# A change to a kernel

A Trainium2 kernel in raw Bass. Each change is traced through the code before it is run; then its result is given, and at the end why.

## The inputs

From the reference program:

~~~python
kernel_name = 'mk_prb_d1_jaxref_r4_2d5e0e'
~~~

The reference program's inputs, by name, type and shape:

~~~text
L0_attn_x: float32 [2, 2048, 512]
L0_attn_Wq: float32 [16, 32, 32]
L0_attn_Wdkv: float32 [16, 128, 32]
L0_attn_Wuk: float32 [16, 128, 32]
L0_attn_Wuv: float32 [16, 128, 32]
L0_attn_ln_g: float32 [16, 128]
L0_attn_ln_b: float32 [16, 128]
L0_attn_Wo_h: float32 [16, 32, 32]
L0_attn_Wo: float32 [512, 512]
L0_attn_bo: float32 [512]
L0_ffn_gate_w: float32 [512, 8]
L0_ffn_gate_b: float32 [8]
L0_ffn_expert_w: float32 [8, 512, 512]
L0_ffn_expert_b: float32 [8, 512]
~~~

## The kernel

This version passes the check below. Parts that the changes do not touch are left out, as marked.

~~~python
import concourse.bass as bass
from concourse import mybir
from contextlib import ExitStack
def layer_kernel(nc, x, Wq, Wdkv, Wuk, Wuv, ln_g, ln_b, Wo_h, Wo, bo,
                 gate_w, gate_b, expert_w, expert_b, out):
    f32, f16, u32, i32 = mybir.dt.float32, mybir.dt.float16, mybir.dt.uint32, mybir.dt.int32
    ALU, ACT, AX = mybir.AluOpType, mybir.ActivationFunctionType, mybir.AxisListType.X
    ds = bass.ds
    B, S, E = x.shape
    H, L, HD = Wdkv.shape
    NE = gate_w.shape[1]
    P = 128
    KB = E // P
    HK = P // HD
    CH = 512
    CT = CH // P
    NC = S // CH
    ST = S // P
    BH = B * H
    V1 = HD + 1
    SCALE = 1.0 / float(L) ** 0.5
    WS = 256.0
    TOP = 2
    NT = B * ST
# ... lines 25 to 27 left out
    FAR = 32768.0
    EPS = 1e-5
# ... lines 30 to 36 stand in the diff
    with ctx:
        def sb(name, shape, dt):
            return ctx.enter_context(nc.sbuf_tensor(name, shape, dt))
        def sem(name):
            return ctx.enter_context(nc.semaphore(name))
        arena1 = sb("arena1", [P, 16384], f32)
        arena2 = sb("arena2", [P, 10304], f32)
        w_hi = sb("w_hi", [P, NE, KB * E], f16)
        w_lo = sb("w_lo", [P, NE, KB * E], f16)
        eb_bc = sb("eb_bc", [P, NE, E], f32)
        comb = sb("comb", [P, KB, E], f32)
        bo_bc = sb("bo_bc", [P, E], f32)
        bv_bc = sb("bv_bc", [P, E], f32)
# ... lines 50 to 59 stand in the diff
        ws_col = sb("ws_col", [P, 1], f32)
        deny = sb("deny", [P, P], f16)
        later = sb("later", [P, 2, 2 * P], f16)
        iota = sb("iota", [P, PT], f32)
        chosen = sb("chosen", [P, TOP, NT, NE], f16)
# ... lines 65 to 72 left out
        def carve(arena):
            at = [0]
            def take(n, dt=f32):
                w = n if dt == f32 else n // 2
                a = arena[:, at[0]:at[0] + w]
                at[0] += w
                assert at[0] <= arena.shape[1], at[0]
                return a if dt == f32 else a.bitcast(dt)
            return take
# ... lines 82 to 89 left out
        b_t = t0(H)
        center = t0(P)
        bdo = t0(KB * P).rearrange("p (k c) -> p k c", k=KB)
# ... lines 93 to 114 stand in the diff
        rs4 = sb("rs4", [P, CT], f32)
        lg = sb("lg", [P, CT, NE], f32)
# ... lines 117 to 138 left out
        r_int2 = tR(NT * TOP).bitcast(i32)
        r_f = tR(NT * TOP)
        r_exp = tR(PT)
# ... lines 142 to 148 stand in the diff
        y_sb = [tD(E) for _ in range(2)]
        ids = tD(PT).bitcast(u32)
        tC = carve(arena2)
# ... lines 152 to 156 left out
        y_g = [[tC(E) for _ in range(TOP)] for _ in range(B)]
        junk = bv_bc[:, :].rearrange("p (r c) -> p r c", r=CT)
        PS = ctx.enter_context(nc.psum_tensor("PS", [P, 8, CH], f32))
# ... lines 160 to 168 stand in the diff
            "xc_in0 xc_in1 o_done otp_ps otc_done proj_ps cure_done yg_in0 yg_in1 acc_done out_done0 out_done1 dveE"
        ).split()}
        def linker(engine, semaphore, base=0):
            n = [0]
            def link(ins):
                n[0] += 1
                ins.then_inc(semaphore, 1)
                engine.wait_ge(semaphore, count(base + n[0]))
            return link, n
        START = 4
        FROM_ZERO = ("id_zero", "id_done", "ids_in", "xg_in0", "xg_in1", "yg_in0", "yg_in1")
        def count(n):
            return n + START
# ... lines 182 to 187 stand in the diff
        k_v = k_dram.rearrange("z (b k r) s -> z b r k s", b=B, k=KB)
        v_v = v_dram.rearrange("(b h) r j f -> b r h (j f)", b=B)
        xn_v = xn_dram.rearrange("(b g p) d -> b p g d", b=B, p=P)
# ... lines 191 to 198 stand in the diff
                d0 = CT * c
                if c == 0:
                    own = [(c, 0, (CH, CH), CH, True), (c, 2, (2 * P, P), 2 * P, True)]
# ... lines 202 to 226 left out
        def _(sp):
            start(sp, 0)
            sp.dma_start(wdkv.rearrange("p (h d) -> p h d", h=H), Wdkv.rearrange("h l d -> l h d")).then_inc(s["w_in"], 16)
            sp.dma_start(wuk.rearrange("p (h d) -> p h d", h=H), Wuk.rearrange("h l d -> l h d")).then_inc(s["w_in"], 16)
            sp.dma_start(wuv.rearrange("p (h d) -> p h d", h=H), Wuv.rearrange("h l d -> l h d")).then_inc(s["w_in"], 16)
            sp.dma_start(wo_raw, Wo.rearrange("(n p) c -> p n c", p=P)).then_inc(s["w_in"], 16)
            sp.wait_ge(s["zeroed"], count(1))
            for j in range(HK):
                r = slice(HD * j, HD * (j + 1))
# ... lines 236 to 267 stand in the diff
                for u in range(2):
                    sp.wait_ge(s["pv_done"], count(NU * (it * 2 + u + 1)))
                    load_head(it * 2 + u + 2, u)
            with sp.Fori(0, PT // 2) as i:
                for u in range(2):
                    sp.wait_ge(s["y_done"], count(i * 2 + u + 1))
# ... lines 274 to 284 left out
        def _(pool):
            g = nc.gpsimd
            start(pool, 1)
            link, _n = linker(pool, s["pool_link"])
# ... lines 289 to 292 left out
            g.memset(deny[:], 0.0)
            link(g.memset(eps[:], EPS))
# ... lines 295 to 303 stand in the diff
            g.iota(token_id[:], [[P, NT]], base=0, channel_multiplier=1)
# ... lines 305 to 313 stand in the diff
            g.affine_select(out=center, in_=center, compare_op=ALU.not_equal, fill=1.0 - 1.0 / L, base=0,
                            pattern=[[-1, P]], channel_multiplier=1)
            g.affine_select(out=tri[:], in_=tri[:], compare_op=ALU.is_ge, fill=LOWEST, base=0,
                            pattern=[[-1, P]], channel_multiplier=1)
# ... lines 318 to 340 stand in the diff
            with pool.Fori(0, NT) as i:
                g.tensor_copy(cur[:, 0:TOP], place_at[:, :, ds(i, 1)].rearrange("p k o -> p (k o)"))
                g.tensor_copy(cur_id[:, 0:1], token_id[:, ds(i, 1)])
                g.drain()
# ... lines 345 to 372 left out
        def _(act):
# ... lines 374 to 379 left out
            act.dma_start(gb_bc[:], gate_b.partition_broadcast(P)).then_inc(s["g_in"], 16)
            act.dma_start(bo_bc[:], bo.partition_broadcast(P)).then_inc(s["g_in"], 16)
            act.dma_start(eb_bc[:], expert_b.partition_broadcast(P)).then_inc(s["g_in"], 16)
            for k in range(KB):
                act.wait_ge(s["wot_ps"], count(k + 1))
                a.activation(wo_t[:, k, :], PS[:, k, :], ACT.Copy).then_inc(s["wot_done"], 1)
# ... lines 386 to 413 stand in the diff
                             ACT.Copy).then_inc(s["m_done"], 1)
            def heads(it, more):
                for kk in range(2 * NU + PV_LAG):
                    if kk < 2 * NU:
# ... lines 418 to 421 left out
                        a.activation(probs[kk % 4][:, 0:off + wb], z[:, 0:off + wb], ACT.Exp,
                                     scale=SCALE).then_inc(s["exp_done"], 1)
# ... lines 424 to 472 left out
        def _(dve):
            v = nc.vector
            start(dve, 3)
            link, n0 = linker(dve, s["dve0"])
            dve.wait_ge(s["g_in"], count(96))
            dve.wait_ge(s["w_in"], count(64))
            def per_head(t):
                return t.rearrange("p (h d) -> p h d", h=H)
            for w, r in ((wuk, gwuk), (wuv, gwuv)):
# ... lines 482 to 535 stand in the diff
                    v.drain()
                    for t in range(CT):
                        v.max_index(idx8[:, t, :], top8[:, t, :], lg[:, t, :])
# ... lines 539 to 569 stand in the diff
            v.memset(r_exp, 0.0)
            v.tensor_tensor(r_m16.rearrange("p (g e) -> p g e", e=NE), chosen[:, 0], chosen[:, 1], ALU.add).then_inc(s["counted"], 1)
# ... lines 572 to 574 left out
            v.tensor_copy(r_tot.rearrange(eg, e=NE), PS[:, 1, 0:NT * NE].rearrange("p (g e) -> p e g", e=NE)).then_inc(s["cnt_done"], 1)
            dve.wait_ge(s["cnt_done"], count(1))
            for e in range(NE):
                c = slice(e * NT, (e + 1) * NT)
                last = v.tensor_tensor_scan(r_incl[:, c], r_ones, r_tot[:, c], 0.0, ALU.mult, ALU.add)
# ... lines 580 to 649 left out
                piece(0, n)
            with dve.Fori(0, BH // 2 - 1) as it:
# ... lines 652 to 660 stand in the diff
                    if u == 0 or more:
                        lo(n + 1, 1 - u)
                    e = dve.value_load(expert_of[0:1, ds(n, 1)], min_val=0, max_val=NE - 1)
                    dve.wait_ge(s["z_ps"], count(n + 1))
# ... lines 665 to 685 left out
        def _(pe):
# ... lines 687 to 706 left out
            for k in range(KB):
                for n in range(4):
                    last = t.transpose(PS[:, k, n * P:(n + 1) * P], wo_raw[:, n, k * P:(k + 1) * P], ident[:])
                last.then_inc(s["wot_ps"], 1)
            pe.wait_ge(s["wqo_in"], count(16 * 2 * HK))
            for k in range(KB):
                pe.wait_ge(s["wot_done"], count(k + 1))
# ... lines 714 to 761 stand in the diff
            t.matmul(PS[:, 1, 0:NT * NE], ones16, r_m16, start=True, stop=True).then_inc(s["cnt_ps"], 1)
# ... lines 763 to 777 left out
            def heads(it, more):
                made = 0
                rows = 0
                for kk in range(2 * NU + PV_LAG + 1):
# ... lines 782 to 831 left out
                    if tk >= 0 and tk % NU in LAST:
# ... lines 833 to 836 left out
                        for r in range(CT):
                            W_ = 2 * HD + V1
# ... lines 839 to 849 left out
            heads(BH // 2 - 1, False)
# ... lines 851 to 859 stand in the diff
                    n = i * 2 + u
# ... lines 861 to 866 stand in the diff
                    for q, (k, x_, w) in enumerate(terms):
                        last = t.matmul(PS[:, u, :], x_[u][:, k, :], w[:, ds(e, 1), k * E:(k + 1) * E].rearrange("p e c -> p (e c)"),
                                        start=q == 0, stop=q == len(terms) - 1)
                    last.then_inc(s["z_ps"], 1)
# ... lines 871 to 913 left out
~~~

## The check

Each version is built for the chip and then run in the instruction-level simulator with its race detector on. The run must end, and the outputs must be finite and agree with the reference within bounds. A version can fail by a data race, a semaphore race, a deadlock, NaN or inf, wrong values, a read of memory that it has not written, or a refusal by the build. The simulator fills memory that was never written with NaN and refuses most reads of bytes that still belong to an earlier tile.

## Change 1, to the kernel above

~~~diff
--- before.py
+++ after.py
@@ -30,7 +30,7 @@
     q_dram = nc.dram_tensor("q_pieces", (2, BH * HD, S), f16, kind="Internal").ap()
     k_dram = nc.dram_tensor("k_pieces", (2, BH * HD, S), f16, kind="Internal").ap()
     v_dram = nc.dram_tensor("v_rows", (BH, P, ST, V1), f32, kind="Internal").ap()
-    xn_dram = nc.dram_tensor("xn_rows", (NT * P, E), f32, kind="Internal").ap()
+    xn_dram = nc.dram_tensor("xn_rows", (NT * P, 2 * E), f16, kind="Internal").ap()
     id_dram = nc.dram_tensor("token_of_place", (P * PT, 1), u32, kind="Internal").ap()
     y_dram = nc.dram_tensor("expert_rows", (PT * P, E), f32, kind="Internal").ap()
     ctx = ExitStack()
@@ -50,10 +50,8 @@
         ident = sb("ident", [P, P], f32)
         ident16 = sb("ident16", [P, P], f16)
         tri = sb("tri", [P, P], f32)
-        head_of = sb("head_of", [P, KB, H], f32)
-        of_head = sb("of_head", [H, KB * P], f32)
         bk = sb("bk", [P, KB], f32)
-        gw_hl = sb("gw_hl", [P, 2, KB, NE], f16)
+        gw_hl = sb("gw_hl", [P, KB, 2, NE], f16)
         gw_raw = sb("gw_raw", [P, KB, NE], f32)
         gb_bc = sb("gb_bc", [P, NE], f32)
         eps = sb("eps", [P, 1], f32)
@@ -93,22 +91,20 @@
         wo_raw = t0(4 * E).rearrange("p (n c) -> p n c", n=4)
         wo_t = t0(KB * E).rearrange("p (k c) -> p k c", k=KB)
         tA = carve(arena2)
-        xhl = tA(CT * KB * 2 * P, f16).rearrange("p (t k z c) -> p t k z c", t=CT, k=KB, z=2)
         q_hi, q_lo, k_hi, k_lo = (tA(KB * CH, f16).rearrange("p (k s) -> p k s", k=KB) for _ in range(4))
-        v_st = tA(CT * H * V1).rearrange("p (h t f) -> p h t f", t=CT, h=H)
-        stage = tA(KB * E)
-        tA = carve(arena1)
-        tA(6 * CT * E)
-        bdq, bdk, bdg, bdv = (tA(KB * P).rearrange("p (k c) -> p k c", k=KB) for _ in range(4))
-        small = tA(CH)
-        sd_buf = tA(CH)[0:H, :]
+        v_st = [tA(CT * H * V1).rearrange("p (h t f) -> p h t f", t=CT, h=H) for _ in range(2)]
+        stage = [tA(E) for _ in range(2)]
         tA = carve(arena1)
         x_in = [tA(CT * E).rearrange("p (t c) -> p t c", t=CT) for _ in range(2)]
         xn = tA(CT * E).rearrange("p (t c) -> p t c", t=CT)
-        x_t = tA(KB * CH).rearrange("p (k s) -> p k s", k=KB)
-        prod = tA(KB * CH).rearrange("p (k s) -> p k s", k=KB)
-        xr = tA(KB * CH).rearrange("p (k s) -> p k s", k=KB)
-        rs_row = small[0:H, 0:CH]
+        x16 = tA(CT * 2 * E, f16).rearrange("p (t z c) -> p t z c", t=CT, z=2)
+        xT = [tA(2 * KB * P, f16).rearrange("p (z k c) -> p z k c", z=2, k=KB) for _ in range(2)]
+        xr = [tA(E) for _ in range(2)]
+        xrT = [tA(KB * P).rearrange("p (k c) -> p k c", k=KB) for _ in range(2)]
+        prod = tA(E)
+        bdq_hl, bdg_hl = (tA(2 * KB * P, f16).rearrange("p (z k c) -> p z k c", z=2, k=KB) for _ in range(2))
+        bdq, bdk, bdg, bdv = (tA(KB * P).rearrange("p (k c) -> p k c", k=KB) for _ in range(4))
+        var, sd, rs = ([sb(f"{name}{u}", [P, H], f32) for u in range(2)] for name in ("var", "sd", "rs"))
         stats = sb("stats", [P, CT, 6], f32)
         mv = sb("mv", [P, CT, 2], f32)
         sd4 = sb("sd4", [P, CT], f32)
@@ -142,7 +138,7 @@
         r_ones = tR(NT)
         ones16 = tR(P, f16)
         tD = carve(arena2)
-        x_g = [tD(E) for _ in range(2)]
+        x_g = [tD(2 * E, f16) for _ in range(2)]
         xg_hi = [tD(E, f16).rearrange("p (k c) -> p k c", k=KB) for _ in range(2)]
         xg_lo = [tD(E, f16).rearrange("p (k c) -> p k c", k=KB) for _ in range(2)]
         z_sb = [tD(E) for _ in range(2)]
@@ -160,9 +156,9 @@
         s = {n: sem(n) for n in (
             "w_in wqo_in g_in zeroed consts wc_ps wc_done gw_done fold_ps fold_done bk_ps bk_done bv_ps bv_done "
             "wot_ps wot_done comb_ps comb_done gates_done dve0 "
-            "x_in0 x_in1 stage_in stage_free pool_link sd4_done xn_done tp_ps xt_done xh_done xl_done y_ps prod_done "
-            "var_ps sd_done rs_done rb_ps xr_done q_ps qh_done ql_done k_ps kh_done kl_done vv_ps v_done lg_ps lg_done "
-            "stored xn_st dveA mv_done "
+            "bd_done x_in0 x_in1 stage_in0 stage_in1 stage_free pool_link mv_done sd4_done xn_done xh_done xl_done tp_ps "
+            "xt_done y_ps q_ps g_ps prod_done var_done sd_done rs_done xr_done tr2_ps xrt_done qh_done ql_done "
+            "k_ps kh_done kl_done vv_ps v_done lg_done dveA x_out0 x_out1 q_out0 q_out1 k_out0 k_out1 v_out0 v_out1 "
             "ld0 ld1 b_zero s1_ps s1_done mx_done m_ps m_done s2_ps exp_done pv_done ot_done tr_ps norm_done dveB "
             "counted cnt_ps cnt_done placed dveR id_zero id_done ids_in cur_done xg_in0 xg_in1 gt_ps gh_done gl_done "
             "z_ps z_done y_done y_st0 y_st1 "
@@ -182,6 +178,12 @@
         def start(engine, part):
             for semaphore in [s[name] for name in s if name not in FROM_ZERO][part::5]:
                 engine.sem_inc(semaphore, START)
+        def wait_stored(engine):
+            for h in range(2):
+                engine.wait_ge(s[f"q_out{h}"], count(16 * 2 * B * NC))
+                engine.wait_ge(s[f"k_out{h}"], count(16 * 2 * B * NC))
+                engine.wait_ge(s[f"x_out{h}"], count(16 * B * NC))
+                engine.wait_ge(s[f"v_out{h}"], count(16 * NC))
         block = ctx.enter_context(nc.Block())
         x_v = x.rearrange("b (g p) d -> b p g d", p=P)
         q_v = q_dram.rearrange("z (b k r) s -> z b r k s", b=B, k=KB)
@@ -191,8 +193,24 @@
         ew_v = expert_w.rearrange("e (k p) o -> p e k o", p=P)
         out_v = out.rearrange("b (t p) d -> b t p d", p=P)
         xc_v = x.rearrange("b (t p) d -> b t p d", p=P)
-        STORES_A = 5
-        A_LINKS = 2
+        A_LINKS = 3
+        PER_IT = B * CT
+        def ahead_tile(i, p, o, more):
+            q = p + o
+            if q < 0 or (q >= PER_IT and not more):
+                return None
+            ii = i + q // PER_IT
+            q %= PER_IT
+            return ii * PER_IT + q, q // CT, q % CT, ii
+        def run_tiles(engine, step):
+            for p in range(-ROWS_AHEAD, 0):
+                step(0, p, True)
+            with engine.Fori(0, NC - 1) as i:
+                for p in range(PER_IT):
+                    step(i, p, True)
+            for p in range(PER_IT):
+                step(NC - 1, p, False)
+        QUERIES_AHEAD, TURN_AHEAD, ROWS_AHEAD = 1, 2, 3
         def head_units():
             units = []
             for c in range(NC):
@@ -236,32 +254,57 @@
                 sp.dma_start(bdq[r, :, r], Wq.rearrange("(k j) i o -> j i k o", j=HK)[j]).then_inc(s["wqo_in"], 16)
                 sp.dma_start(bdo[r, :, r], Wo_h.rearrange("(k j) e d -> j e k d", j=HK)[j]).then_inc(s["wqo_in"], 16)
             sp.wait_ge(s["comb_done"], count(KB))
-            with sp.Fori(0, NC) as i:
-                for u in range(B):
-                    n = i * B + u
-                    sp.wait_ge(s["xn_done"], count(n * CT))
-                    sp.dma_start(x_in[u], x_v[u][:, ds(i * CT, CT), :]).then_inc(s[f"x_in{u}"], 16)
-                    sp.wait_ge(s["stage_free"], count(n))
-                    sp.dma_start(stage.rearrange("p (k o) -> p k o", k=KB),
-                                 ew_v[:, ds(n, 1), :, :].rearrange("p e k o -> p (e k) o")).then_inc(s["stage_in"], 16)
-                    sp.wait_ge(s["xn_done"], count((n + 1) * CT))
-                    sp.dma_start(xn_v[u][:, ds(i * CT, CT), :], xn).then_inc(s["xn_st"], 16)
-                    sp.wait_ge(s["ql_done"], count((n + 1) * KB))
+            for u in range(B):
+                sp.dma_start(x_in[u], x_v[u][:, 0:CT, :]).then_inc(s[f"x_in{u}"], 16)
+            def step(i, p, more):
+                at = ahead_tile(i, p, 1, more)
+                if at:
+                    n, u, tl, ii = at
+                    sp.wait_ge(s["stage_free"], count(n - 1))
+                    sp.dma_start(stage[tl % 2], ew_v[:, ds(ii * B + u, 1), tl, :].rearrange("p e o -> p (e o)")
+                                 ).then_inc(s[f"stage_in{tl % 2}"], 16)
+                at = ahead_tile(i, p, ROWS_AHEAD, more)
+                if at and at[2] == CT - 1:
+                    n, u, tl, ii = at
+                    if more and not (isinstance(ii, int) and ii == NC - 1):
+                        sp.wait_ge(s["xn_done"], count(n + 1))
+                        sp.dma_start(x_in[u], x_v[u][:, ds((ii + 1) * CT, CT), :]).then_inc(s[f"x_in{u}"], 16)
+                at = ahead_tile(i, p, 0, more)
+                if at and at[2] % 2:
+                    n, u, tl, ii = at
+                    h = tl // 2
+                    sp.wait_ge(s["kl_done"], count(n + 1))
+                    for z, a in enumerate((k_hi, k_lo)):
+                        sp.dma_start(k_v[z][u][:, :, ds(ii * CH + h * 2 * P, 2 * P)],
+                                     a[:, :, h * 2 * P:(h + 1) * 2 * P]).then_inc(s[f"k_out{h}"], 16)
+                    if tl == CT - 1:
+                        sp.wait_ge(s["v_done"], count(n + 1))
+                        sp.dma_start(v_v[u][:, :, ds(ii * (CT * V1), CT * V1)],
+                                     v_st[u].rearrange("p h t f -> p h (t f)")).then_inc(s[f"v_out{u}"], 16)
+                at = ahead_tile(i, p, ROWS_AHEAD, more)
+                if at and at[2] % 2:
+                    n, u, tl, ii = at
+                    h = tl // 2
+                    sp.wait_ge(s["xl_done"], count(n + 1))
+                    sp.dma_start(xn_v[u][:, ds(ii * CT + h * 2, 2), :],
+                                 x16[:, h * 2:h * 2 + 2].rearrange("p t z c -> p t (z c)")).then_inc(s[f"x_out{h}"], 16)
+                at = ahead_tile(i, p, QUERIES_AHEAD, more)
+                if at and at[2] % 2:
+                    n, u, tl, ii = at
+                    h = tl // 2
+                    sp.wait_ge(s["ql_done"], count(n + 1))
                     for z, a in enumerate((q_hi, q_lo)):
-                        sp.dma_start(q_v[z][u][:, :, ds(i * CH, CH)], a).then_inc(s["stored"], 16)
-                    sp.wait_ge(s["kl_done"], count((n + 1) * KB))
-                    for z, a in enumerate((k_hi, k_lo)):
-                        sp.dma_start(k_v[z][u][:, :, ds(i * CH, CH)], a).then_inc(s["stored"], 16)
-                    sp.wait_ge(s["v_done"], count((n + 1) * KB))
-                    sp.dma_start(v_v[u][:, :, ds(i * (CT * V1), CT * V1)], v_st.rearrange("p h t f -> p h (t f)")).then_inc(s["stored"], 16)
-            sp.wait_ge(s["stored"], count(16 * STORES_A * B * NC))
+                        sp.dma_start(q_v[z][u][:, :, ds(ii * CH + h * 2 * P, 2 * P)],
+                                     a[:, :, h * 2 * P:(h + 1) * 2 * P]).then_inc(s[f"q_out{h}"], 16)
+            run_tiles(sp, step)
+            wait_stored(sp)
             def load_head(bh, u):
                 for st, dram, order in ((q_st[u], q_dram, (0, 0, 1)), (k_st[u], k_dram, (0, 1, 0))):
                     for g, z in enumerate(order):
                         sp.dma_start(st[HD * g:HD * (g + 1), :], dram[z][ds(bh * HD, HD), :]).then_inc(s[f"ld{u}"], 16)
                 sp.dma_start(v_sb[u], v_dram[ds(bh, 1), :, :, :].rearrange("o r j f -> (o r) j f")).then_inc(s[f"ld{u}"], 16)
             sp.wait_ge(s["b_zero"], count(1))
-            sp.wait_ge(s["stage_free"], count(B * NC))
+            sp.wait_ge(s["stage_free"], count(NT))
             load_head(0, 0)
             load_head(1, 1)
             with sp.Fori(0, BH // 2 - 1) as it:
@@ -295,9 +338,7 @@
             g.memset(ident[:], 0.0)
             g.memset(ident16[:], 0.0)
             g.memset(center, -1.0 / L)
-            g.memset(tri[:], 0.0)
-            g.memset(head_of[:], 0.0)
-            link(g.memset(of_head[:], 1.0))
+            link(g.memset(tri[:], 0.0))
             g.sem_inc(s["zeroed"], 1)
             g.iota(iota[:], [[1, PT]], base=0, channel_multiplier=0, allow_small_or_imprecise_dtypes=True)
             g.memset(upper[:], 1.0)
@@ -305,9 +346,6 @@
             link(g.memset(zero_ids[:], 0))
             g.affine_select(out=upper[:], in_=upper[:], compare_op=ALU.is_gt, fill=0.0, base=0,
                             pattern=[[1, P]], channel_multiplier=-1)
-            for k in range(KB):
-                for j in range(HK):
-                    link(g.memset(head_of[HD * j:HD * (j + 1), k, k * HK + j:k * HK + j + 1], 1.0 / L))
             for m in (ident, ident16):
                 g.affine_select(out=m[:], in_=m[:], compare_op=ALU.not_equal, fill=1.0, base=0,
                                 pattern=[[-1, P]], channel_multiplier=1)
@@ -318,23 +356,30 @@
             g.affine_select(out=deny[:], in_=deny[:], compare_op=ALU.not_equal, fill=FAR, base=0,
                             pattern=[[-1, P]], channel_multiplier=1)
             g.affine_select(out=later[:], in_=later[:], compare_op=ALU.is_ge, fill=-FAR, base=0,
-                            pattern=[[-P, 2], [1, 2 * P]], channel_multiplier=-1)
-            link(g.affine_select(out=of_head[:], in_=of_head[:], compare_op=ALU.is_ge, fill=0.0, base=0,
-                                 pattern=[[1, KB * P]], channel_multiplier=-HD))
-            g.affine_select(out=of_head[:], in_=of_head[:], compare_op=ALU.is_ge, fill=0.0, base=HD - 1,
-                            pattern=[[-1, KB * P]], channel_multiplier=HD).then_inc(s["consts"], 1)
+                            pattern=[[-P, 2], [1, 2 * P]], channel_multiplier=-1).then_inc(s["consts"], 1)
             base = _n[0]
-            with pool.Fori(0, NC) as i:
-                for u in range(B):
-                    n = i * B + u
+            def step(i, p, more):
+                at = ahead_tile(i, p, QUERIES_AHEAD, more)
+                if at:
+                    n, u, tl, ii = at
+                    pool.wait_ge(s["rs_done"], count(n + 1))
+                    pool.wait_ge(s["tr2_ps"], count(n - 1))
+                    g.tensor_tensor(xr[tl % 2].rearrange("p (h d) -> p h d", h=H), xn[:, tl, :].rearrange("p (h d) -> p h d", h=H),
+                                    rs[tl % 2][:].unsqueeze(2).to_broadcast([P, H, HD]), ALU.mult).then_inc(s["xr_done"], 1)
+                at = ahead_tile(i, p, 0, more)
+                if at:
+                    n, u, tl, ii = at
                     lnk, cnt = linker(pool, s["pool_link"], n * 2 + base)
-                    pool.wait_ge(s["stage_in"], count((n + 1) * 16))
-                    lnk(g.tensor_tensor(stage, stage, ws_col[:].to_broadcast([P, KB * E]), ALU.mult))
-                    hi = w_hi[:, ds(n, 1), :].rearrange("p e c -> p (e c)")
-                    lo = w_lo[:, ds(n, 1), :].rearrange("p e c -> p (e c)")
-                    lnk(g.tensor_copy(hi, stage))
-                    g.tensor_tensor(lo, stage, hi, ALU.subtract).then_inc(s["stage_free"], 1)
+                    w = stage[tl % 2]
+                    pool.wait_ge(s[f"stage_in{tl % 2}"], count((ii * (PER_IT // 2) + u * (CT // 2) + tl // 2 + 1) * 16))
+                    lnk(g.tensor_tensor(w, w, ws_col[:].to_broadcast([P, E]), ALU.mult))
+                    hi = w_hi[:, ds(ii * B + u, 1), tl * E:(tl + 1) * E].rearrange("p e c -> p (e c)")
+                    lo = w_lo[:, ds(ii * B + u, 1), tl * E:(tl + 1) * E].rearrange("p e c -> p (e c)")
+                    lnk(g.tensor_copy(hi, w))
+                    g.tensor_tensor(lo, w, hi, ALU.subtract).then_inc(s["stage_free"], 1)
                     assert cnt[0] == 2
+            assert CT == KB
+            run_tiles(pool, step)
             pool.dma_start(id_dram.rearrange("(p t) o -> p (t o)", p=P), zero_ids[:]).then_inc(s["id_zero"], 16)
             pool.wait_ge(s["id_zero"], 16)
             pool.wait_ge(s["placed"], count(1))
@@ -386,28 +431,54 @@
             for k in range(KB):
                 act.wait_ge(s["comb_ps"], count(k + 1))
                 a.activation(comb[:, k, :], PS[:, 4 + k, :], ACT.Copy).then_inc(s["comb_done"], 1)
-            with act.Fori(0, NC) as i:
-                for u in range(B):
-                    n = i * B + u
-                    act.wait_ge(s["mv_done"], count(n + 1))
-                    a.activation(sd4[:], mv[:, :, 1], ACT.Sqrt, bias=eps[:]).then_inc(s["sd4_done"], 1)
-                    act.wait_ge(s["xr_done"], count(n * KB))
+            def spread(chunk):
+                act.wait_ge(s["mv_done"], count(chunk + 1))
+                a.activation(sd4[:], mv[:, :, 1], ACT.Sqrt, bias=eps[:]).then_inc(s["sd4_done"], 1)
+            def step(i, p, more):
+                at = ahead_tile(i, p, 0, more)
+                if at:
+                    n, u, tl, ii = at
+                    act.wait_ge(s["tr2_ps"], count(n + 1))
+                    act.wait_ge(s["vv_ps"], count(n - 1))
+                    a.activation(xrT[tl % 2].rearrange("p k c -> p (k c)"), PS[:, 4, :], ACT.Copy).then_inc(s["xrt_done"], 1)
+                at = ahead_tile(i, p, ROWS_AHEAD, more)
+                if at:
+                    n, u, tl, ii = at
+                    act.wait_ge(s["xn_done"], count(n + 1))
+                    act.wait_ge(s["tp_ps"], count(n - CT + 1))
+                    act.wait_ge(s[f"x_out{tl // 2}"], count((ii * B + u) * 16))
+                    a.activation(x16[:, tl, 0], xn[:, tl], ACT.Copy).then_inc(s["xh_done"], 1)
+                at = ahead_tile(i, p, QUERIES_AHEAD, more)
+                if at:
+                    n, u, tl, ii = at
+                    act.wait_ge(s["q_ps"], count(n + 1))
+                    act.wait_ge(s[f"q_out{tl // 2}"], count((ii * B + u) * 32))
+                    a.activation(q_hi[:, :, tl * P:(tl + 1) * P], PS[:, 1, :].rearrange("p (k c) -> p k c", k=KB), ACT.Copy,
+                                 scale=1.0 / WS).then_inc(s["qh_done"], 1)
+                    act.wait_ge(s["var_done"], count(n + 1))
+                    act.wait_ge(s["rs_done"], count(n - 1))
+                    a.activation(sd[tl % 2][:], var[tl % 2][:], ACT.Sqrt, bias=eps[:], scale=1.0 / WS).then_inc(s["sd_done"], 1)
+                at = ahead_tile(i, p, TURN_AHEAD, more)
+                if at:
+                    n, u, tl, ii = at
+                    act.wait_ge(s["tp_ps"], count(n + 1))
+                    act.wait_ge(s["g_ps"], count(n - 1))
+                    a.activation(xT[tl % 2].rearrange("p z k c -> p (z k c)"), PS[:, 2:4, :].rearrange("p z c -> p (z c)"),
+                                 ACT.Copy).then_inc(s["xt_done"], 1)
+                at = ahead_tile(i, p, 0, more)
+                if at:
+                    n, u, tl, ii = at
+                    act.wait_ge(s["k_ps"], count(n + 1))
+                    act.wait_ge(s[f"k_out{tl // 2}"], count((ii * B + u) * 32))
                     for k in range(KB):
-                        act.wait_ge(s["tp_ps"], count(n * KB + k + 1))
-                        a.activation(x_t[:, k, :], PS[:, k, :], ACT.Copy).then_inc(s["xt_done"], 1)
-                    for k in range(KB):
-                        act.wait_ge(s["xt_done"], count(n * KB + k + 1))
-                        a.activation(xhl[:, :, k, 0, :], x_t[:, k, :].rearrange("p (t c) -> p t c", t=CT),
-                                     ACT.Copy).then_inc(s["xh_done"], 1)
-                    act.wait_ge(s["stored"], count(n * 16 * STORES_A))
-                    for k in range(KB):
-                        act.wait_ge(s["q_ps"], count(n * KB + k + 1))
-                        a.activation(q_hi[:, k, :], PS[:, k, :], ACT.Copy).then_inc(s["qh_done"], 1)
-                    act.wait_ge(s["var_ps"], count(n + 1))
-                    a.activation(sd_buf, PS[0:H, 4, :], ACT.Sqrt, bias=eps[0:H, :]).then_inc(s["sd_done"], 1)
-                    for k in range(KB):
-                        act.wait_ge(s["k_ps"], count(n * KB + k + 1))
-                        a.activation(k_hi[:, k, :], PS[:, k, :], ACT.Identity, bias=bk[:, k:k + 1]).then_inc(s["kh_done"], 1)
+                        last = a.activation(k_hi[:, k, tl * P:(tl + 1) * P], PS[:, 5, k * P:(k + 1) * P], ACT.Identity,
+                                            bias=bk[:, k:k + 1])
+                    last.then_inc(s["kh_done"], 1)
+                at = ahead_tile(i, p, ROWS_AHEAD + 1, more)
+                if at and at[2] == 0:
+                    spread(at[3] * B + at[1])
+            spread(0)
+            run_tiles(act, step)
             def max_row(sh, w, c):
                 act.wait_ge(s["m_ps"], count(sh * NC + c + 1))
                 a.activation(q_st[w][3 * HD:3 * HD + 1, c * CH:(c + 1) * CH], PS[3 * HD:3 * HD + 1, 7, :],
@@ -482,54 +553,93 @@
                 last = v.tensor_tensor(per_head(r), per_head(w), g_t.unsqueeze(2).to_broadcast([P, H, HD]), ALU.mult)
             last.then_inc(s["gw_done"], 1)
             link(v.tensor_scalar(gw_raw[:], gw_raw[:], WS, None, ALU.mult))
-            link(v.tensor_copy(gw_hl[:, 0], gw_raw[:]))
-            v.tensor_tensor(gw_hl[:, 1], gw_raw[:], gw_hl[:, 0], ALU.subtract).then_inc(s["gates_done"], 1)
+            link(v.tensor_copy(gw_hl[:, :, 0], gw_raw[:]))
+            v.tensor_tensor(gw_hl[:, :, 1], gw_raw[:], gw_hl[:, :, 0], ALU.subtract).then_inc(s["gates_done"], 1)
             dve.wait_ge(s["wc_ps"], count(1))
             v.tensor_copy(wc, PS[:, 0, :]).then_inc(s["wc_done"], 1)
             dve.wait_ge(s["fold_ps"], count(1))
-            for b, bd in ((1, bdk), (2, bdg), (3, bdv)):
+            for b, bd, scale in ((1, bdk, 1.0), (2, bdg, WS / L), (3, bdv, 1.0)):
                 for j in range(HK):
                     r = slice(HD * j, HD * (j + 1))
-                    last = v.tensor_copy(bd[r, :, r], PS[r, b, 0:P].rearrange("p (k c) -> p k c", k=KB))
+                    v.tensor_scalar(bd[r, :, r], PS[r, b, 0:P].rearrange("p (k c) -> p k c", k=KB), scale, None, ALU.mult)
             v.tensor_copy(bk[:], PS[:, 4, 0:KB])
             v.tensor_copy(bv_bc[:], PS[:, 5, :]).then_inc(s["fold_done"], 1)
+            dve.wait_ge(s["wqo_in"], count(16 * 2 * HK))
+            link(v.tensor_scalar(bdq, bdq, WS, None, ALU.mult))
+            v.tensor_copy(bdg_hl[:, 0], bdg)
+            link(v.tensor_copy(bdq_hl[:, 0], bdq))
+            v.tensor_tensor(bdg_hl[:, 1], bdg, bdg_hl[:, 0], ALU.subtract)
+            v.tensor_tensor(bdq_hl[:, 1], bdq, bdq_hl[:, 0], ALU.subtract).then_inc(s["bd_done"], 1)
             dve.wait_ge(s["consts"], count(1))
-            link(v.memset(v_st[:, :, :, HD:V1], 1.0))
-            with dve.Fori(0, NC) as i:
-                for u in range(B):
-                    n = i * B + u
-                    lnk, cnt = linker(dve, s["dveA"], n * A_LINKS)
-                    dve.wait_ge(s[f"x_in{u}"], count((i + 1) * 16))
-                    for t in range(CT):
-                        v.bn_stats(stats[:, t, :], x_in[u][:, t, :])
-                    v.drain()
-                    for t in range(CT):
-                        last = v.bn_aggr(mv[:, t, :], stats[:, t, :])
-                    last.then_inc(s["mv_done"], 1)
-                    dve.wait_ge(s["sd4_done"], count(n + 1))
-                    lnk(v.reciprocal(rs4[:], sd4[:]))
-                    dve.wait_ge(s["tp_ps"], count(n * KB))
-                    dve.wait_ge(s["xn_st"], count(n * 16))
-                    for t in range(CT):
-                        v.tensor_scalar(xn[:, t, :], x_in[u][:, t, :], mv[:, t, 0:1], rs4[:, t:t + 1],
-                                        ALU.subtract, ALU.mult).then_inc(s["xn_done"], 1)
+            for u in range(2):
+                last = v.memset(v_st[u][:, :, :, HD:V1], 1.0)
+            link(last)
+            def means(u, ii):
+                dve.wait_ge(s[f"x_in{u}"], count((ii + 1) * 16))
+                for t in range(CT):
+                    v.bn_stats(stats[:, t, :], x_in[u][:, t, :])
+                v.drain()
+                for t in range(CT):
+                    last = v.bn_aggr(mv[:, t, :], stats[:, t, :])
+                last.then_inc(s["mv_done"], 1)
+            def step(i, p, more):
+                at = ahead_tile(i, p, ROWS_AHEAD, more)
+                if at:
+                    n, u, tl, ii = at
+                    chunk = ii * B + u
+                    if tl == 0:
+                        lnk, cnt = linker(dve, s["dveA"], chunk * A_LINKS)
+                        dve.wait_ge(s["sd4_done"], count(chunk + 1))
+                        lnk(v.reciprocal(rs4[:], sd4[:]))
+                    dve.wait_ge(s["xr_done"], count(n - CT + 1))
+                    v.tensor_scalar(xn[:, tl, :], x_in[u][:, tl, :], mv[:, tl, 0:1], rs4[:, tl:tl + 1],
+                                    ALU.subtract, ALU.mult).then_inc(s["xn_done"], 1)
+                at = ahead_tile(i, p, QUERIES_AHEAD, more)
+                if at:
+                    n, u, tl, ii = at
+                    dve.wait_ge(s["y_ps"], count(n + 1))
+                    dve.wait_ge(s["sd_done"], count(n - 1))
+                    v.tensor_tensor(prod, PS[:, 0, :], xn[:, tl, :], ALU.mult).then_inc(s["prod_done"], 1)
+                    dve.wait_ge(s["prod_done"], count(n + 1))
+                    v.reduce_sum(var[tl % 2][:], prod.rearrange("p (h d) -> p h d", h=H), AX).then_inc(s["var_done"], 1)
+                at = ahead_tile(i, p, ROWS_AHEAD, more)
+                if at:
+                    n, u, tl, ii = at
+                    dve.wait_ge(s["xh_done"], count(n + 1))
+                    v.tensor_tensor(x16[:, tl, 1], xn[:, tl], x16[:, tl, 0], ALU.subtract).then_inc(s["xl_done"], 1)
+                at = ahead_tile(i, p, QUERIES_AHEAD, more)
+                if at:
+                    n, u, tl, ii = at
+                    dve.wait_ge(s["qh_done"], count(n + 1))
+                    v.scalar_tensor_tensor(out=q_lo[:, :, tl * P:(tl + 1) * P], in0=PS[:, 1, :].rearrange("p (k c) -> p k c", k=KB),
+                                           scalar=1.0 / WS, in1=q_hi[:, :, tl * P:(tl + 1) * P],
+                                           op0=ALU.mult, op1=ALU.subtract).then_inc(s["ql_done"], 1)
+                    dve.wait_ge(s["sd_done"], count(n + 1))
+                    dve.wait_ge(s["xr_done"], count(n - 1))
+                    v.reciprocal(rs[tl % 2][:], sd[tl % 2][:]).then_inc(s["rs_done"], 1)
+                at = ahead_tile(i, p, 0, more)
+                if at:
+                    n, u, tl, ii = at
+                    dve.wait_ge(s["kh_done"], count(n + 1))
                     for k in range(KB):
-                        dve.wait_ge(s["xh_done"], count(n * KB + k + 1))
-                        v.tensor_tensor(xhl[:, :, k, 1, :], x_t[:, k, :].rearrange("p (t c) -> p t c", t=CT),
-                                        xhl[:, :, k, 0, :], ALU.subtract).then_inc(s["xl_done"], 1)
-                    for k in range(KB):
-                        dve.wait_ge(s["y_ps"], count(n * KB + k + 1))
-                        v.tensor_tensor(prod[:, k, :], PS[:, 4 + k, :], x_t[:, k, :], ALU.mult).then_inc(s["prod_done"], 1)
-                    for k in range(KB):
-                        dve.wait_ge(s["qh_done"], count(n * KB + k + 1))
-                        v.tensor_tensor(q_lo[:, k, :], PS[:, k, :], q_hi[:, k, :], ALU.subtract).then_inc(s["ql_done"], 1)
-                    dve.wait_ge(s["lg_ps"], count(n + 1))
-                    ins = v.scalar_tensor_tensor(out=lg[:], in0=PS[:, 5, 0:CT * NE].rearrange("p (t e) -> p t e", t=CT),
-                                                 scalar=1.0 / WS, in1=gb_bc[:].unsqueeze(1).to_broadcast([P, CT, NE]),
-                                                 op0=ALU.mult, op1=ALU.add)
-                    ins.then_inc(s["lg_done"], 1)
-                    dve.wait_ge(s["sd_done"], count(n + 1))
-                    v.reciprocal(rs_row, sd_buf).then_inc(s["rs_done"], 1)
+                        c = slice(tl * P, (tl + 1) * P)
+                        last = v.scalar_tensor_tensor(out=k_lo[:, k, c], in0=PS[:, 5, k * P:(k + 1) * P], scalar=bk[:, k:k + 1],
+                                                      in1=k_hi[:, k, c], op0=ALU.add, op1=ALU.subtract)
+                    last.then_inc(s["kl_done"], 1)
+                    dve.wait_ge(s["vv_ps"], count(n + 1))
+                    dve.wait_ge(s[f"v_out{u}"], count(ii * 16))
+                    v.tensor_tensor(v_st[u][:, :, tl, 0:HD], PS[:, 6, :].rearrange("p (h d) -> p h d", h=H),
+                                    bv_bc[:].rearrange("p (h d) -> p h d", h=H), ALU.add).then_inc(s["v_done"], 1)
+                at = ahead_tile(i, p, QUERIES_AHEAD, more)
+                if at and at[2] == CT - 1:
+                    n, u, tl, ii = at
+                    lnk, cnt = linker(dve, s["dveA"], (ii * B + u) * A_LINKS + 1)
+                    dve.wait_ge(s["g_ps"], count(n + 1))
+                    G = PS[:, 7, 0:CT * 2 * NE].rearrange("p (t z e) -> p t z e", t=CT, z=2)
+                    lnk(v.scalar_tensor_tensor(out=lg[:], in0=G[:, :, 0, :], scalar=1.0 / WS,
+                                               in1=gb_bc[:].unsqueeze(1).to_broadcast([P, CT, NE]), op0=ALU.mult, op1=ALU.add))
+                    v.scalar_tensor_tensor(out=lg[:], in0=G[:, :, 1, :], scalar=1.0 / WS, in1=lg[:],
+                                           op0=ALU.mult, op1=ALU.add).then_inc(s["lg_done"], 1)
                     v.drain()
                     for t in range(CT):
                         v.max(top8[:, t, :], lg[:, t, :])
@@ -539,31 +649,22 @@
                     v.drain()
                     lnk(v.tensor_copy(idxf[:], idx8[:]))
                     for k in range(TOP):
-                        v.tensor_tensor(chosen[:, k, ds(i * CT + u * ST, CT), :],
+                        v.tensor_tensor(chosen[:, k, ds(ii * CT + u * ST, CT), :],
                                         iota[:, 0:NE].unsqueeze(1).to_broadcast([P, CT, NE]),
                                         idxf[:, :, k:k + 1].to_broadcast([P, CT, NE]), ALU.is_equal)
-                    for k in range(KB):
-                        dve.wait_ge(s["rb_ps"], count(n * KB + k + 1))
-                        v.tensor_tensor(xr[:, k, :], PS[:, 4 + k, :], x_t[:, k, :], ALU.mult).then_inc(s["xr_done"], 1)
-                    for k in range(KB):
-                        dve.wait_ge(s["kh_done"], count(n * KB + k + 1))
-                        v.scalar_tensor_tensor(out=k_lo[:, k, :], in0=PS[:, k, :], scalar=bk[:, k:k + 1],
-                                               in1=k_hi[:, k, :], op0=ALU.add, op1=ALU.subtract).then_inc(s["kl_done"], 1)
-                    for k in range(KB):
-                        dve.wait_ge(s["vv_ps"], count(n * KB + k + 1))
-                        v.tensor_tensor(v_st[:, HK * k:HK * (k + 1), :, 0:HD].rearrange("p h t d -> p t h d"),
-                                        PS[:, 4 + k, :].rearrange("p (t h d) -> p t h d", t=CT, h=HK),
-                                        bv_bc[:, k * P:(k + 1) * P].rearrange("p (h d) -> p h d", h=HK)
-                                        .unsqueeze(1).to_broadcast([P, CT, HK, HD]), ALU.add).then_inc(s["v_done"], 1)
-                    assert cnt[0] == A_LINKS, cnt
-            dve.wait_ge(s["stage_free"], count(B * NC))
-            dve.wait_ge(s["stored"], count(16 * STORES_A * B * NC))
+                    assert cnt[0] == A_LINKS - 1
+                at = ahead_tile(i, p, ROWS_AHEAD + 1, more)
+                if at and at[2] == 0:
+                    means(at[1], at[3])
+            means(0, 0)
+            run_tiles(dve, step)
+            dve.wait_ge(s["stage_free"], count(NT))
+            wait_stored(dve)
             for w in range(2):
                 v.memset(k_st[w][3 * HD:3 * HD + 1, :], -MS)
             v.memset(pm[:], LOWEST)
             v.memset(PS[:, 6, :], 0.0).then_inc(s["b_zero"], 1)
             dve.wait_ge(s["b_zero"], count(1))
-            dve.wait_ge(s["xn_st"], count(16 * B * NC))
             lnk, cnt = linker(dve, s["dveR"])
             v.memset(ones16, 1.0)
             v.memset(r_ones, 1.0)
@@ -652,9 +753,9 @@
                 heads(it, True)
             heads(BH // 2 - 1, False)
             def lo(n, u):
-                dve.wait_ge(s["gh_done"], count(n + 1))
-                v.tensor_tensor(xg_lo[u].rearrange("p k c -> p (k c)"), PS[:, 4 + u, :],
-                                xg_hi[u].rearrange("p k c -> p (k c)"), ALU.subtract).then_inc(s["gl_done"], 1)
+                dve.wait_ge(s["gt_ps"], count(n + 1))
+                dve.wait_ge(s["z_ps"], count(n - 1))
+                v.tensor_copy(xg_lo[u].rearrange("p k c -> p (k c)"), PS[:, 6 + u, :]).then_inc(s["gl_done"], 1)
             def experts(i, more):
                 for u in range(2):
                     n = i * 2 + u
@@ -714,48 +815,65 @@
                 t.matmul(PS[:, 4 + k, :], bdo[:, k, :], wo_t[:, k, :], start=True, stop=True).then_inc(s["comb_ps"], 1)
             pe.wait_ge(s["comb_done"], count(KB))
             pe.wait_ge(s["gates_done"], count(1))
-            with pe.Fori(0, NC) as i:
-                for u in range(B):
-                    n = i * B + u
-                    for tl in range(CT):
-                        pe.wait_ge(s["xn_done"], count(n * CT + tl + 1))
-                        if tl == 0:
-                            pe.wait_ge(s["kl_done"], count(n * KB))
+            pe.wait_ge(s["bd_done"], count(1))
+            def step(i, p, more):
+                at = ahead_tile(i, p, 0, more)
+                if at:
+                    n, u, tl, ii = at
+                    pe.wait_ge(s["xr_done"], count(n + 1))
+                    pe.wait_ge(s["xrt_done"], count(n))
+                    for k in range(KB):
+                        last = t.transpose(PS[:, 4, k * P:(k + 1) * P], xr[tl % 2][:, k * P:(k + 1) * P], ident[:])
+                    last.then_inc(s["tr2_ps"], 1)
+                at = ahead_tile(i, p, QUERIES_AHEAD, more)
+                if at:
+                    n, u, tl, ii = at
+                    pe.wait_ge(s["xt_done"], count(n + 1))
+                    pe.wait_ge(s["prod_done"], count(n))
+                    x_ = xT[tl % 2]
+                    pairs = ((0, 0), (1, 0), (0, 1))
+                    for k in range(KB):
+                        for q, (z, w) in enumerate(pairs):
+                            last = t.matmul(PS[:, 0, k * P:(k + 1) * P], x_[:, z, k, :], bdg_hl[:, w, k, :],
+                                            start=q == 0, stop=q == len(pairs) - 1)
+                    last.then_inc(s["y_ps"], 1)
+                    pe.wait_ge(s["ql_done"], count(n))
+                    for k in range(KB):
+                        for q, (z, w) in enumerate(pairs):
+                            last = t.matmul(PS[:, 1, k * P:(k + 1) * P], bdq_hl[:, w, k, :], x_[:, z, k, :],
+                                            start=q == 0, stop=q == len(pairs) - 1)
+                    last.then_inc(s["q_ps"], 1)
+                    if tl == 0:
+                        pe.wait_ge(s["lg_done"], count(ii * B + u))
+                    for k in range(KB):
+                        for z in range(2):
+                            last = t.matmul(PS[:, 7, tl * 2 * NE:(tl + 1) * 2 * NE], x_[:, z, k, :],
+                                            gw_hl[:, k].rearrange("p y e -> p (y e)"),
+                                            start=(k, z) == (0, 0), stop=(k, z) == (KB - 1, 1))
+                    last.then_inc(s["g_ps"], 1)
+                at = ahead_tile(i, p, TURN_AHEAD, more)
+                if at:
+                    n, u, tl, ii = at
+                    pe.wait_ge(s["xl_done"], count(n + 1))
+                    pe.wait_ge(s["xt_done"], count(n))
+                    for z in range(2):
                         for k in range(KB):
-                            last = t.transpose(PS[:, k, tl * P:(tl + 1) * P], xn[:, tl, k * P:(k + 1) * P], ident[:])
-                            if tl == CT - 1:
-                                last.then_inc(s["tp_ps"], 1)
-                    pe.wait_ge(s["v_done"], count(n * KB))
+                            last = t.matmul(PS[:, 2 + z, k * P:(k + 1) * P], x16[:, tl, z, k * P:(k + 1) * P], ident16[:],
+                                            start=True, stop=True)
+                    last.then_inc(s["tp_ps"], 1)
+                at = ahead_tile(i, p, 0, more)
+                if at:
+                    n, u, tl, ii = at
+                    pe.wait_ge(s["xrt_done"], count(n + 1))
+                    pe.wait_ge(s["kl_done"], count(n))
                     for k in range(KB):
-                        pe.wait_ge(s["xt_done"], count(n * KB + k + 1))
-                        t.matmul(PS[:, 4 + k, :], bdg[:, k, :], x_t[:, k, :], start=True, stop=True).then_inc(s["y_ps"], 1)
-                        t.matmul(PS[:, k, :], bdq[:, k, :], x_t[:, k, :], start=True, stop=True).then_inc(s["q_ps"], 1)
-                    pe.wait_ge(s["prod_done"], count(n * KB + KB))
-                    pe.wait_ge(s["xl_done"], count(n * KB + KB))
-                    for tl in range(CT):
-                        terms = [(k, z, y) for k in range(KB) for z in range(2) for y in range(2)]
-                        for q, (k, z, y) in enumerate(terms):
-                            last = t.matmul(PS[:, 5, tl * NE:(tl + 1) * NE], xhl[:, tl, k, z, :], gw_hl[:, y, k, :],
-                                            start=q == 0, stop=q == len(terms) - 1)
-                    last.then_inc(s["lg_ps"], 1)
+                        last = t.matmul(PS[:, 5, k * P:(k + 1) * P], bdk[:, k, :], xrT[tl % 2][:, k, :], start=True, stop=True)
+                    last.then_inc(s["k_ps"], 1)
+                    pe.wait_ge(s["v_done"], count(n))
                     for k in range(KB):
-                        last = t.matmul(PS[0:H, 4, :], head_of[:, k, :], prod[:, k, :], start=k == 0, stop=k == KB - 1)
-                    last.then_inc(s["var_ps"], 1)
-                    pe.wait_ge(s["rs_done"], count(n + 1))
-                    pe.wait_ge(s["lg_done"], count(n + 1))
-                    for k in range(KB):
-                        t.matmul(PS[:, 4 + k, :], of_head[:, k * P:(k + 1) * P], rs_row, start=True,
-                                 stop=True).then_inc(s["rb_ps"], 1)
-                    for k in range(KB):
-                        pe.wait_ge(s["xr_done"], count(n * KB + k + 1))
-                        pe.wait_ge(s["ql_done"], count(n * KB + k + 1))
-                        t.matmul(PS[:, k, :], bdk[:, k, :], xr[:, k, :], start=True, stop=True).then_inc(s["k_ps"], 1)
-                        for tl in range(CT):
-                            last = t.matmul(PS[:, 4 + k, tl * P:(tl + 1) * P], xr[:, k, tl * P:(tl + 1) * P],
-                                            bdv[:, k, :], start=True, stop=True)
-                        last.then_inc(s["vv_ps"], 1)
-            pe.wait_ge(s["kl_done"], count(B * NC * KB))
-            pe.wait_ge(s["v_done"], count(B * NC * KB))
+                        last = t.matmul(PS[:, 6, k * P:(k + 1) * P], xrT[tl % 2][:, k, :], bdv[:, k, :], start=True, stop=True)
+                    last.then_inc(s["vv_ps"], 1)
+            run_tiles(pe, step)
             pe.wait_ge(s["b_zero"], count(1))
             pe.wait_ge(s["counted"], count(1))
             t.matmul(PS[:, 0, 0:NT * NE], upper[:], r_m16, start=True, stop=True)
@@ -851,9 +969,12 @@
             pe.wait_ge(s["norm_done"], count(NC * BH))
             def turn(n, i, u):
                 pe.wait_ge(s[f"xg_in{u}"], (i + 1) * 16)
+                pe.wait_ge(s["gh_done"], count(n - 1))
                 pe.wait_ge(s["gl_done"], count(n - 1))
                 for k in range(KB):
-                    last = t.transpose(PS[:, 4 + u, k * P:(k + 1) * P], x_g[u][:, k * P:(k + 1) * P], ident[:])
+                    for z in range(2):
+                        last = t.matmul(PS[:, 4 + 2 * z + u, k * P:(k + 1) * P], x_g[u][:, z * E + k * P:z * E + (k + 1) * P],
+                                        ident16[:], start=True, stop=True)
                 last.then_inc(s["gt_ps"], 1)
             def experts(i, more):
                 for u in range(2):
@@ -861,6 +982,7 @@
                     if u == 0 or more:
                         turn(n + 1, i + u, 1 - u)
                     e = pe.value_load(expert_of[0:1, ds(n, 1)], min_val=0, max_val=NE - 1)
+                    pe.wait_ge(s["gh_done"], count(n + 1))
                     pe.wait_ge(s["gl_done"], count(n + 1))
                     pe.wait_ge(s["z_done"], count(n - 1))
                     terms = [(k, x_, w) for k in range(KB) for x_, w in ((xg_hi, w_hi), (xg_lo, w_hi), (xg_hi, w_lo))]
~~~

### Trace

1. Hunks in diff order.
- `xn_dram` becomes f16 with 2E columns.
- `head_of` and `of_head` go; `gw_hl` is re-laid as `[P, KB, 2, NE]`.
- Arenas are recarved: `x16`, `xT`, `xr`, `xrT`, `bdq_hl`, `bdg_hl`, two `v_st`, two `stage`; `var`, `sd`, `rs` are new SBUF tensors.
- `x_g` becomes f16.
- Semaphores: `stored` and `xn_st` are replaced by `x_out/q_out/k_out/v_out`; `bd_done`, `g_ps`, `tr2_ps` and others are new.
- `wait_stored`, `ahead_tile` and `run_tiles` are new; `A_LINKS` goes from 2 to 3; the lags are 1, 2 and 3.
- The phase-A loops of SP, Pool, ACT, DVE and PE become per-tile steps over banks 0 to 7.
- The expert transpose uses f16 matmuls into banks 4+u and 6+u.

2. Shapes. The old loop indexed experts with `i * B + u`. E = 512, HD = 32 and NC = 4 fit the carves, with CT = KB = 4, H = 16, B = 2 and NE = 8. Does the new carve fit? Arena1 needs 4096 + 2048 + 2048 + 1024 + 1024 + 1024 + 512 + 1024 + 2048 = 14848 of 16384 words. Arena2 needs 4096 + 4224 + 1024 = 9344 of 10304. Separate tensors shrink, since `of_head` alone was 2048 bytes per partition and the six new ones take 384. Both fit.

3. Is `bdg_hl` read before `bdg` has landed? `link(v.tensor_scalar(bdq, bdq, WS, ...))` waits for a later DVE instruction than the writes of `bdg`, and VectorE is strict FIFO by the Trainium skill's PSUM page. `wqo_in` at `count(16 * 2 * HK)` covers all eight loads. PE waits for `bd_done`. Closed.

4. Weight stage: can a slot be overwritten early? SP loads tile n after `stage_free` reaches `count(n - 1)`, so tile n-2 is finished. Pool waits for `(ii*4 + u*2 + tl//2 + 1)*16`: n = 0 gives 16 on parity 0, n = 9 gives 80 on parity 1, and n = 31 gives 256. These match the loads issued on each parity. Nothing is wrong here.

5. `xn` slot reuse: DVE writes tile n after `xr_done` at `count(n - CT + 1)`, so Pool's read of tile n-4 is over. ACT's read of that tile precedes `xh_done`, which DVE awaited before its `x16[:, tl, 1]` write. For `x16`, ACT waits for `tp_ps` at `count(n - CT + 1)` and for the prior chunk's `x_out`. The slots are protected.

6. Banks 0 to 6: y waits for `prod_done` at n, q for `ql_done`, the 2:4 pair for `xt_done`, bank 4 for `xrt_done`, bank 5 for `kl_done`, bank 6 for `v_done`. Bank 7 waits at `tl == 0` for `lg_done` of the prior chunk. Each bank's accumulation groups run one after another. The Trainium skill's PSUM page says `first_mm` clears bits and not data, so finished column groups keep their sums.

7. Loads of `x_in`: the reload happens for tile q = 3 at p = 0 and q = 7 at p = 4, each after `xn_done` at n+1. Within the Fori the index reaches `ii + 1` = 3 at most, and the last pass loads nothing. `means` waits for `(ii + 1) * 16`, which matches. Closed.

8. DVE's own chain `dveA`. At `ROWS_AHEAD`, tl = 0, the base is `chunk * A_LINKS` and one link is made. At `QUERIES_AHEAD`, tl = CT-1, the base is `(ii * B + u) * A_LINKS + 1` and two links are made. The assumed order is therefore reciprocal c, logits c, index copy c, reciprocal c+1. Do the lags keep that order?

9. By hand:
- p = -3: q = 0, chunk 0, tl = 0. The reciprocal increments `dveA` to START + 1 and waits for `count(0 + 1)` = 5. Value 5, passes.
- p = -2, -1, 0: rows tiles 1, 2, 3; query tiles -1 (absent at p = -3), then 0 at p = -1 and 1 at p = 0. No further link. `means(1, 0)` runs at p = 0, since p + 4 = 4.
- p = 1: the rows tile is q = 4, so u = 1, tl = 0, chunk 1. `linker(dve, s["dveA"], chunk * A_LINKS)` has base 3. The reciprocal raises the value to 6, and the link waits for `count(3 + 1)` = 8.
- The chunk 0 links need query tile 3, which is p + 1 = 3, so p = 2.

10. Correction to step 9: query tile 0 occurs at p = -1, and absent query tiles occur at both p = -3 and p = -2? For p = -2 the sum p + 1 is -1, so `q < 0` returns None. That is consistent and adds no increment.

11. Can anyone else supply the missing two increments? `link` does `ins.then_inc(semaphore, 1)` and then `engine.wait_ge(...)` on the same engine, here `dve`. The printed increments of `dveA` are the reciprocal, the first logits instruction and the `idxf` copy, all on DVE. The latter two stand behind the blocked wait. START is a single addition of 4, already counted. The value stays at 6 against 8.

12. Does another engine's order matter? No: DVE gets to p = 1 once `sd4_done` for chunk 1 arrives. ACT issues that through `spread` at the end of its p = 0 step, after `mv_done` from DVE's p = 0. The other waits up to there run forward: PE's y for tile p+1 needs `xt_done` from ACT's prior step, and Pool's `xr` needs `rs_done` from DVE's same step. Nothing blocks earlier, and the stall follows.

13. Remaining places. `xg_lo` is copied from banks 6+u after `gt_ps` and `z_ps`, and PE waits for `gh_done` and `gl_done`. The ACT half of `gh_done` lies in left-out lines. This part runs only after phase A, which cannot finish.

14. Forecast: the ranking puts the `dveA` wait first. It is certain on every schedule and sits in the first chunk pair, before any output is written. No race or illegal operand was found ahead of it. DVE should wait for 8 with 6 delivered, the other engines should run dry behind it, and the run should end as a deadlock.

Verdict before the run: it deadlocks (chance of passing: 4 in 100).

### Result

The version deadlocked.

~~~text
DeadlockException: Deadlock detected!
simulate(): machine quiescent with 5 timeline(s) still parked — deadlock:
  Core 0: DVE waits for an instruction of its own.
  The program has branches, so an instruction said to be still to come may never run.
  Core 0: DVE is stuck at I-2211 (EventSemaphore, just before kernel.py:595): dveA (Sem152) is 6 and must be >= 8. DVE I-2203 (Reciprocal, kernel.py:593) adds 1 on each pass of its loop, and DVE is stuck in that loop at I-2211; 10 more instructions would add to it.
  Core 0: ACT is stuck at I-1131 (EventSemaphore, just before kernel.py:450): xn_done (Sem129) is 8 and must be >= 9. DVE I-2151 (TensorScalarPtr, kernel.py:595) adds 1 on each pass of its loop, and DVE is stuck in that loop at I-2211; 12 more instructions would add to it.
  Core 0: PE is stuck at I-4260 (EventSemaphore, just before kernel.py:826): xr_done (Sem141) is 6 and must be >= 7. PL I-575 (TensorTensor, kernel.py:367) adds 1 on each pass of its loop, and PL is stuck in that loop at I-610; 14 more instructions would add to it.
  Core 0: PL is stuck at I-610 (RegisterAlu, just before kernel.py:367): rs_done (Sem140) is 6 and must be >= 7. DVE I-2167 (Reciprocal, kernel.py:619) adds 1 on each pass of its loop, and DVE is stuck in that loop at I-2211; 14 more instructions would add to it.
  Core 0: SP is stuck at I-156 (DMACopy, kernel.py:278): kl_done (Sem148) is 5 and must be >= 6. DVE I-2174 (TensorScalarPtr, kernel.py:626) adds 1 on each pass of its loop, and DVE is stuck in that loop at I-2211; 15 more instructions would add to it.
~~~

## Trying a fix

Steps 8 to 11 found this: DVE holds `dveA` at 6 and needs 8 in the chunk 1 `reciprocal`. The lags issue that link before chunk 0's two logits links. A repair can count each chain in its own order, so the logits pair gets a semaphore of its own.

~~~diff
--- before.py
+++ after.py
@@ -163,5 +163,5 @@
             "counted cnt_ps cnt_done placed dveR id_zero id_done ids_in cur_done xg_in0 xg_in1 gt_ps gh_done gl_done "
             "z_ps z_done y_done y_st0 y_st1 "
-            "xc_in0 xc_in1 o_done otp_ps otc_done proj_ps cure_done yg_in0 yg_in1 acc_done out_done0 out_done1 dveE"
+            "xc_in0 xc_in1 o_done otp_ps otc_done proj_ps cure_done yg_in0 yg_in1 acc_done out_done0 out_done1 dveE dveL"
         ).split()}
         def linker(engine, semaphore, base=0):
@@ -194,5 +194,5 @@
         out_v = out.rearrange("b (t p) d -> b t p d", p=P)
         xc_v = x.rearrange("b (t p) d -> b t p d", p=P)
-        A_LINKS = 3
+        A_LINKS = 2
         PER_IT = B * CT
         def ahead_tile(i, p, o, more):
@@ -589,5 +589,5 @@
                     chunk = ii * B + u
                     if tl == 0:
-                        lnk, cnt = linker(dve, s["dveA"], chunk * A_LINKS)
+                        lnk, cnt = linker(dve, s["dveA"], chunk)
                         dve.wait_ge(s["sd4_done"], count(chunk + 1))
                         lnk(v.reciprocal(rs4[:], sd4[:]))
@@ -634,5 +634,5 @@
                 if at and at[2] == CT - 1:
                     n, u, tl, ii = at
-                    lnk, cnt = linker(dve, s["dveA"], (ii * B + u) * A_LINKS + 1)
+                    lnk, cnt = linker(dve, s["dveL"], (ii * B + u) * A_LINKS)
                     dve.wait_ge(s["g_ps"], count(n + 1))
                     G = PS[:, 7, 0:CT * 2 * NE].rearrange("p (t z e) -> p t z e", t=CT, z=2)
@@ -653,5 +653,5 @@
                                         iota[:, 0:NE].unsqueeze(1).to_broadcast([P, CT, NE]),
                                         idxf[:, :, k:k + 1].to_broadcast([P, CT, NE]), ALU.is_equal)
-                    assert cnt[0] == A_LINKS - 1
+                    assert cnt[0] == A_LINKS
                 at = ahead_tile(i, p, ROWS_AHEAD + 1, more)
                 if at and at[2] == 0:
~~~

Each `reciprocal` now waits for its chunk number plus one on `dveA`, and the logits pair for 2c+1 and 2c+2 on `dveL`, in issue order through the last pass, where no further reciprocal comes. The new name at the end of the list shifts no other start and needs one more semaphore. The remaining waits of the per-tile steps recount cleanly. The main risk is a fault hidden behind the deadlock, likeliest in the expert part, whose ACT and Pool lines are left out. Chance of passing: 77 in 100.

The patched version passed the check.

The pass confirms that the split removes the `dveA` stall and that nothing behind it fails the check; the patched version was not run on a chip. It cures the fault, keeps the lags and overlap, and costs one semaphore. The forecast's "the last pass, where no further reciprocal comes" is false: chunk 7's `reciprocal` comes there at p = 1, and p = 5, which brings one in each earlier pass, brings none. Its remark on left-out ACT and Pool lines was a guess.

## Why change 1 failed

The deciding rule comes from the code: `link` waits for an absolute count, so to wait for its own instruction its base must equal the link increments issued on that semaphore before its linker's first link. A smaller base lets the wait pass early, and a larger one waits for increments that here stand behind the wait. Before the change each pass of the DVE loop finished both links of chunk n before chunk n + 1, so `n * A_LINKS` was that number. A chip would be expected to hang too, since after the START addition every printed increment of `dveA` is on DVE, which cannot pass its wait; that was not run.

The trace in hindsight. The forecast was right, and for the real cause; steps 8, 9 and 11 decided it. Step 9 has one slip, "query tiles -1 (absent at p = -3)": tile -1 belongs to p = -2, and p = -3 gives -2. Step 10 sets both as absent, and no increment changes. Step 12's account of the reach agrees with the message. Step 2's dimensions agree with the printed input shapes. Step 13 left the ACT side of `gh_done` open because its lines are left out. The pass of the patched version supports steps 3 to 7 under the simulator only.

To carry over. When a loop is software-pipelined with different lags, and links from two stages share one semaphore with computed bases, list the increments in issue order through the prologue and the first chunk change, and compare each wait with that list.
